# A change to a kernel

A Trainium2 kernel in raw Bass. Each change is traced through the code before it is run; then its result is given, and at the end why.

## The inputs

From the reference program:

~~~python
kernel_name = 'mk_adaln_attn_ffn_d1_seqx_r8_6bf23b'
~~~

The reference program's inputs, by name, type and shape:

~~~text
x: float32 [2, 512, 128]
cond_8: float32 [2, 8]
L0_cond_W_up: float32 [8, 256, 128]
L0_cond_b_up: float32 [8, 256]
L0_cond_W_gate: float32 [8, 256, 128]
L0_cond_b_gate: float32 [8, 256]
L0_cond_W_down: float32 [8, 128, 256]
L0_cond_b_down: float32 [8, 128]
L0_attn_Wq: float32 [128, 128]
L0_attn_bq: float32 [128]
L0_attn_Wk: float32 [128, 128]
L0_attn_bk: float32 [128]
L0_attn_Wv: float32 [128, 128]
L0_attn_bv: float32 [128]
L0_attn_Wo: float32 [128, 128]
L0_attn_bo: float32 [128]
L0_attn_conv_w: float32 [16, 16, 3]
L0_attn_conv_b: float32 [16]
L0_cond2_W_base: float32 [128, 128]
L0_cond2_b_base: float32 [128]
L0_cond2_As: float32 [8, 16, 128]
L0_cond2_Bs: float32 [8, 128, 16]
L0_ffn_wg: float32 [128, 8]
L0_ffn_w1: float32 [8, 128, 512]
L0_ffn_b1: float32 [8, 512]
L0_ffn_w2: float32 [8, 512, 128]
L0_ffn_b2: float32 [8, 128]
~~~

## The kernel

This version passes the check below. Parts that the changes do not touch are left out, as marked.

~~~python
import numpy as np
import concourse.bass as bass
from concourse import mybir
from contextlib import ExitStack
B, S, C = 2, 512, 128
H, DH, TAPS = 16, 8, 3
E, HE, HID = 8, 256, 512
T = B * S
NT = T // 128
QT = S // 128
G = 4
NG = H // G
U = G * QT
RING = 8
AHEAD = 4
TURN = 10
TILE = (0, 1, 3, 2, 1, 0, 3, 2)
AT_PE = {(0, 5): 12, (0, 10): 0, (0, 12): 2, (0, 14): 3, (1, 1): 6, (1, 3): 1, (NG - 1, 10): 4,
         (NG - 1, 13): 5}
AT_ACT = {(0, 11): 0, (0, 13): 2, (0, 15): 3, (NG - 1, 11): 4, (NG - 1, 14): 5}
AT_DVE = {(0, 6): 12, (0, 15): 3, (1, 2): 6, (1, 4): 1, (1, 9): 8, (NG - 1, 10): 9, (NG - 1, 12): 10,
          (NG - 1, 14): 5}
CAP = T // E
VW = 32
NJ = HID // 128
BQ, BK, BO, BB, CW = 0, 1, 2, 3, 4
CB = CW + H * TAPS
B1 = CB + H
WG = B1 + E * NJ
LW = WG + E
BV = LW + B
NCOLS = BV + C
WU, EB = 0, HE
WGT = EB + 5
WD = WGT + HE
EW = WD + 2 * C
ID, TRI, IO8, IP, IOTA = 0, 128, 256, 264, 272
NCONST = IOTA + E * CAP
def build(nc, cond, wexp, xT, wqkvo, lora, cols, b2row, w1, w2, consts, blank, out, swap, table):
    f32, f32r = mybir.dt.float32, mybir.dt.float32r
    u32 = mybir.dt.uint32
    ALU, ACT, AX = mybir.AluOpType, mybir.ActivationFunctionType, mybir.AxisListType
    with ExitStack() as ctx:
        def sb(name, shape, dt=f32):
            return ctx.enter_context(nc.sbuf_tensor(name, shape, dt))
        def sem(name):
            return ctx.enter_context(nc.semaphore(name))
        banks = [ctx.enter_context(nc.psum_tensor(n, [128, 512], f32))
                 for n in ("sc0", "sc1", "sc2", "sc3", "tp0", "tp1", "pvbank", "misc")]
        SC, TP, PV, MISC = banks[0:4], banks[4:6], banks[6], banks[7]
        FRONT = [banks[0:4], banks[4:8]]
        condS = sb("condS", [1, B * E])
        cmax = sb("cmax", [1, B * 8])
        cidx = sb("cidx", [1, B * 8], u32)
        we = sb("we", [128, B, EW])
        hb = sb("hb", [128, B, 2])
# ... lines 57 to 66 left out
        w2s = sb("w2s", [128, E, NJ, C])
        cst = sb("cst", [128, NCONST])
        ones = sb("ones", [128, 128])
        ones_r = sb("ones_r", [128, 128], f32r)
        tri_r = sb("tri_r", [128, 128], f32r)
        ident = cst[:, ID:ID + 128]
        RAW = sb("RAW", [128, S])
        yT = sb("yT", [128, B, S])
# ... lines 75 to 77 left out
        V = sb("V", [128, B, QT, H, DH])
# ... lines 79 to 90 left out
        PT = sb("PT", [128, 16 * S])
        rec = sb("rec", [128, QT, 2, G // 2])
        O = sb("O", [128, QT, C])
        OT = sb("OT", [128, S])
        q32 = [RAW, OT]
        x1T, zT = yT[:, 0, :], yT[:, 1, :]
        X1 = sb("X1", [128, NT, C])
        Zh = sb("Zh", [128, NT, C], f32r)
        Zl = sb("Zl", [128, NT, C], f32r)
        lg = sb("lg", [128, QT, E])
        es = sb("es", [128, QT, E])
        eq = sb("eq", [128, QT, E])
        mask = sb("mask", [128, NT, E], f32r)
        r1 = sb("r1", [128, 7, QT])
        slot = sb("slot", [128, NT])
        entry = sb("entry", [128, NT, 2])
        at_row = sb("at_row", [128, NT], u32)
        held = sb("held", [128, E, 2])
        to_row = sb("to_row", [128, E], u32)
        D = sb("D", [128, NT, T], f32r)
        flat = PT[:, :]
        half, cross_words = 8 * S, 4 * QT * 96
        PTA = flat[:, 0:half].rearrange("p (g k c) -> p g k c", g=G, k=QT)
        PTB = flat[:, half:half + 2 * cross_words].rearrange("p (w i k c) -> p w i k c", w=2, k=QT, i=4)
        PTC = flat[:, half + 2 * cross_words:16 * S].rearrange("p (w k c) -> p w k c", w=2, k=QT)
        staging = w2s[:, :, :, :].rearrange("p e j c -> p (e j c)")
        TB = staging[:, 0:2 * cross_words].rearrange("p (w i k c) -> p w i k c", w=2, k=QT, i=4)
        PTX = staging[:, cross_words:cross_words + 2048].rearrange("p (h k c) -> p h k c", h=2, k=QT)
        Ub = [[flat[:, (4 * b + i) * 512:(4 * b + i + 1) * 512] for i in range(2)] for b in range(B)]
        Tb = [[flat[:, (4 * b + 2 + i) * 512:(4 * b + 3 + i) * 512] for i in range(2)] for b in range(B)]
        Sb_ = [[flat[:, 4096 + (4 * b + i) * 512:4096 + (4 * b + i + 1) * 512] for i in range(2)] for b in range(B)]
        Hb = [[flat[:, 4096 + (4 * b + 2 + i) * 512:4096 + (4 * b + 3 + i) * 512] for i in range(2)] for b in range(B)]
        DT = flat[:, 0:1024]
        HT = [flat[:, 1024 + 512 * i:1536 + 512 * i].rearrange("p (j s) -> p j s", j=NJ) for i in range(2)]
        EO = flat[:, 2048:3072].rearrange("p (e m) -> p e m", e=E)
        EOg = flat[:, 3072:4096].rearrange("p (e m) -> p e m", e=E)
        STAGE_BANK = [[MISC] * 8, [TP[0], SC[2], SC[3], TP[1], MISC, PV, SC[2], TP[0]]]
        names = """spare cond cmax cidx up0 up1 down0 down1 xt0 xt1 wq lora cols b2 w1 w2 cst outd
            hb bsc ones kpad vpad wefmm wefe
            mlp ut sm hm ymm yev qmm kmm vmm qev qhi qlo kev vev
            cw ac d kc hi lo sc mx ex tp tpx eva evx tb tm0 tm1 ts0 ts1 vst pv raw
            otr rcp on o2t ote wo x1 xtr xte zmm zte ztr zhi zlo lgm nl nla nr msk cum
            slt gm wzm wze disp0 dsp dtea dted onr k0 kl0 eo hmm heva hevd eom
            blank dump tix tid tabw tabr six eog add""".split()
        s = {n: sem("s_" + n) for n in names}
        block = ctx.enter_context(nc.Block())
        def last_pair(b, g, u):
            return b == B - 1 and isinstance(g, int) and g == NG - 1 and u >= U // 2
        def by_blocks(b, g, u):
            return u % 8 in (0, 3, 5) and not last_pair(b, g, u)
        def tile_of(b, g, u):
            return u % QT if last_pair(b, g, u) else TILE[u % 8]
        def by_pe(b, g, u):
            at = u % 8 // 2 if last_pair(b, g, u) else (None, 0, 1, None, 2, None, 3, 4)[u % 8]
            return 10 * (NG * b + g) + 5 * (u // 8) + at
        def nth_blocks(b, g, u):
            return 6 * (NG * b + g) + 3 * (u // 8) + (0, 3, 5).index(u % 8)
        @block.sync
        def _(sp):
            sp.dma_start(condS[:, :], cond).then_inc(s["cond"], 16)
            sp.dma_start(xTs[:, 0:S], xT[:, 0:S]).then_inc(s["xt0"], 16)
            sp.wait_ge(s["cidx"], B)
            for b in range(B):
                e = sp.value_load(cidx[0:1, 8 * b:8 * b + 1], min_val=0, max_val=E - 1)
                for part, at, end in (("up", 0, WGT), ("down", WGT, EW)):
                    sp.dma_start(we[:, b:b + 1, at:end], wexp[bass.ds(e, 1), :, at:end]
                                 .rearrange("e p n -> p e n")).then_inc(s[f"{part}{b}"], 16)
                if b == 0:
                    sp.dma_start(xTs[:, S:T], xT[:, S:T]).then_inc(s["xt1"], 16)
            sp.dma_start(cst[:, :], consts).then_inc(s["cst"], 16)
            sp.dma_start(w1s[:, :, :], w1).then_inc(s["w1"], 16)
            sp.dma_start(b2s[:, :], b2row).then_inc(s["b2"], 16)
            sp.dma_start(table, blank).then_inc(s["blank"], 16)
            sp.dma_start(out[T:2 * T, :].rearrange("(p a) c -> p (a c)", p=128), xT).then_inc(s["dump"], 16)
            def cross(pair, w, gi):
                sp.wait_ge(s["tb"], 3 * pair + 3)
                sp.wait_ge(s["pv"], pair)
                sp.dma_start(swap[:, w, :, :], TB[:, w, :, :, :].rearrange("p i k c -> p i (k c)"))\
                    .then_inc(s[f"ts{w}"], 16)
                sp.wait_ge(s[f"ts{w}"], 16 * gi + 16)
                by_source = swap.rearrange("(i p) w j n -> p w j i n", i=4)
                for j in range(4):
                    sp.dma_start(PTB[32 * j:32 * j + 32, w, :, :, :].rearrange("p i k c -> p i (k c)"),
                                 by_source[:, w, j, :, :]).then_inc(s[f"tm{w}"], 16)
            with sp.Fori(0, B * NG - 1) as g:
                for w in range(2):
                    cross(2 * g + w, w, g)
            cross(2 * (B * NG - 1), 0, B * NG - 1)
            sp.wait_ge(s["pv"], 4 * NG + 2)
            sp.dma_start(w2s[:, :, :, :], w2).then_inc(s["w2"], 16)
            rows = out[0:T, :].rearrange("(t p) c -> p t c", p=128)
            for b in range(B):
                sp.wait_ge(s["xte"], b + 1)
                sp.dma_start(rows[:, QT * b:QT * (b + 1), :], X1[:, QT * b:QT * (b + 1), :]).then_inc(s["outd"], 16)
            sp.wait_ge(s["tabw"], 16 * NT)
            sp.dma_start(held[:, :, :], table[E:, :].rearrange("(p e) c -> p e c", e=E)).then_inc(s["tabr"], 16)
            sp.wait_ge(s["outd"], 16 * B)
            sp.wait_ge(s["dump"], 16)
            sp.wait_ge(s["add"], 16 * E)
        @block.gpsimd
        def _(pool):
            pool.memset(ones[:, :], 1.0).then_inc(s["ones"], 1)
            for b in range(B):
                pool.memset(Kp[:, b, 0:1], 0.0).then_inc(s["kpad"], 1)
                pool.memset(Kp[:, b, S + 1:S + 2], 0.0).then_inc(s["kpad"], 1)
            pool.memset(Vst[:, :, :, DH:DH + 1], 1.0).then_inc(s["vpad"], 1)
            pool.memset(Vst[:, :, :, DH + 1:VW], 0.0).then_inc(s["vpad"], 1)
            pool.wait_ge(s["cols"], 16)
            def fetch_taps(hd, o, n):
                src = col[:, CW + TAPS * o:CW + TAPS * (o + 1)] if isinstance(o, int) else \
                    col[:, bass.ds(CW + TAPS * o, TAPS)]
                if not isinstance(hd, int) or hd > 1:
                    pool.wait_ge(s["d"], hd - 1)
                pool.tensor_copy(cwS[:, n, :], src).then_inc(s["cw"], 1)
            def low_half(hd, n):
                pool.wait_ge(s["cw"], hd + 2)
                pool.wait_ge(s["hi"], hd + 1)
                pool.tensor_tensor(Kl[:, n, :], kc[:, n, :], Kh[:, n, :].bitcast(f32), ALU.subtract)\
                    .then_inc(s["lo"], 1)
            def outer_taps(hd, b, n):
                pool.tensor_scalar(ta[:, :], Kp[:, b, 0:S], cwS[:, n, 0:1], 1.0, ALU.mult, ALU.mult)\
                    .then_inc(s["ac"], 1)
                pool.tensor_scalar(tc_[:, :], Kp[:, b, 2:S + 2], cwS[:, n, 2:3], 1.0, ALU.mult, ALU.mult)\
                    .then_inc(s["ac"], 1)
                pool.wait_ge(s["ac"], 2 * hd)
                if not isinstance(hd, int) or hd >= 2:
                    pool.wait_ge(s["kc"], hd - 1)
                pool.tensor_tensor(td[:, n, :], ta[:, :], tc_[:, :], ALU.add).then_inc(s["d"], 1)
            pool.wait_ge(s["kpad"], 2 * B)
            fetch_taps(1, 1, 1)
# ... lines 221 to 230 left out
            def group(b, g):
                for j in range(G):
                    hd = H * b + G * g + j
                    o = G * g + j + 4
                    over = isinstance(g, int) and o >= H
                    if isinstance(g, int) and hd + 4 >= B * H:
                        if hd + 2 < B * H:
                            pool.wait_ge(s["hi"], hd + 3)
                            pool.tensor_tensor(Kl[:, j % 2, :], kc[:, j % 2, :], Kh[:, j % 2, :].bitcast(f32),
                                               ALU.subtract).then_inc(s["lo"], 1)
                        continue
                    fetch_taps(hd + 4, o - H if over else o, j % 2)
                    low_half(hd + 2, j % 2)
                    outer_taps(hd + 4, b + 1 if over else b, j % 2)
            for b in range(B):
                with pool.Fori(0, NG - 1) as g:
                    group(b, g)
                group(b, NG - 1)
            pool.wait_ge(s["cst"], 16)
            pool.tensor_copy(entry[:, :, 0], cst[:, IP:IP + NT]).then_inc(s["tid"], 1)
            pool.wait_ge(s["tid"], 1)
            pool.wait_ge(s["blank"], 16)
            for b in range(B):
                pool.wait_ge(s["tix"], b + 1)
                for t in range(QT * b, QT * (b + 1)):
                    pool.indirect_dma_start(table, bass.IndirectOffsetOnAxis(at_row[:, t:t + 1], 0), entry[:, t, :],
                                            None, bounds_check=E * CAP + E - 1, oob_is_err=False)\
                        .then_inc(s["tabw"], 16)
            pool.wait_ge(s["outd"], 16 * B)
            pool.wait_ge(s["dump"], 16)
            pool.wait_ge(s["six"], 1)
            for e in range(E):
                pool.wait_ge(s["eog"], e + 1)
                pool.indirect_dma_start(out, bass.IndirectOffsetOnAxis(to_row[:, e:e + 1], 0), EOg[:, e, :], None,
                                        bounds_check=2 * T - 1, oob_is_err=True, compute_op=ALU.add)\
                    .then_inc(s["add"], 16)
        @block.scalar
        def _(act):
            act.dma_start(col[:, :], cols).then_inc(s["cols"], 16)
            act.dma_start(lo_w[:, :, :], lora).then_inc(s["lora"], 16)
            act.dma_start(wq[:, :, :], wqkvo).then_inc(s["wq"], 16)
            act.wait_ge(s["spare"], 1)
            act.activation(spare[:, 2:3], spare[:, 0:1], ACT.Copy).then_inc(s["ex"], 1)
            act.activation(spare[:, 3:4], spare[:, 1:2], ACT.Copy).then_inc(s["eva"], 1)
            for b in range(B):
                act.wait_ge(s["hb"], b + 1)
                for i in range(2):
                    act.wait_ge(s["mlp"], 4 * b + i + 1)
# ... lines 279 to 282 left out
            def y(b):
                act.wait_ge(s["ymm"], b + 1)
                act.activation(yT[:, b, :], FRONT[b][0][:, :], ACT.Identity, bias=we[:, b, EB + 4:EB + 5])\
                    .then_inc(s["yev"], 1)
            def keys(b):
                act.wait_ge(s["kmm"], b + 1)
                act.activation(Kp[:, b, 1:S + 1], FRONT[b][1][:, :], ACT.Identity, bias=col[:, BK:BK + 1])\
                    .then_inc(s["kev"], 1)
            def high_queries(b):
                act.wait_ge(s["qev"], b + 1)
                act.activation(Qh[:, b, :], q32[b][:, :], ACT.Copy).then_inc(s["qhi"], 1)
            def high_first(hd):
                act.wait_ge(s["kc"], hd + 1)
                act.activation(Kh[:, hd, :], kc[:, hd, :], ACT.Copy).then_inc(s["hi"], 1)
# ... lines 297 to 303 left out
            def high_half(hd, n):
                act.wait_ge(s["kc"], hd + 1)
                act.wait_ge(s["sc"], QT * (hd - 1))
                act.activation(Kh[:, n, :], kc[:, n, :], ACT.Copy).then_inc(s["hi"], 1)
            def exp(n, k):
                act.wait_ge(s["mx"], n + 2)
                act.activation(Pb[:, k, :], Pb[:, k, :], ACT.Exp, bias=nbias[:, k:k + 1], scale=-1.0)\
                    .then_inc(s["ex"], 1)
            def stage_values(b, g):
                act.wait_ge(s["pv"], 2 * (NG * b + g) + 1)
                src = V[:, b, :, bass.ds(G * g, G), :] if not isinstance(g, int) else \
                    V[:, b, :, G * g:G * g + G, :]
                act.activation(Vst[:, :, :, 0:DH], src, ACT.Copy).then_inc(s["vst"], 1)
            def after(b, k):
                tiles = slice(QT * b, QT * (b + 1))
                bank = STAGE_BANK[b][k]
                by_token = bank[:, :].rearrange("p (t m) -> p t m", t=QT)
# ... lines 321 to 326 left out
                elif k == 3:
                    act.wait_ge(s["nl"], b + 1)
                    act.activation(es[:, :, :], lg[:, :, :], ACT.Exp).then_inc(s["nla"], 1)
                elif k == 4:
                    act.wait_ge(s["xtr"], b + 1)
                    act.activation(X1[:, tiles, :], by_token, ACT.Copy).then_inc(s["xte"], 1)
                elif k == 5:
                    act.wait_ge(s["ztr"], b + 1)
                    act.activation(Zh[:, tiles, :], by_token, ACT.Copy).then_inc(s["zhi"], 1)
            def unit(b, g, u):
                n = U * (NG * b + g) + u
# ... lines 338 to 365 left out
            act.wait_ge(s["ones"], 1)
            act.wait_ge(s["cst"], 16)
            act.activation(ones_r[:, :], ones[:, :], ACT.Copy).then_inc(s["onr"], 1)
            act.activation(tri_r[:, :], cst[:, TRI:TRI + 128], ACT.Copy).then_inc(s["onr"], 1)
            with act.Fori(0, NG - 1) as g:
                for u in range(TURN, U + TURN):
# ... lines 372 to 380 left out
            def hidden(e):
                act.wait_ge(s["hmm"], e + 1)
                if e >= 2:
                    act.wait_ge(s["eom"], e - 1)
                for j in range(NJ):
                    act.activation(HT[0][:, j, :], SC[2][:, j * 128:(j + 1) * 128], ACT.Relu,
                                   bias=col[:, B1 + NJ * e + j:B1 + NJ * e + j + 1]).then_inc(s["heva"], 1)
# ... lines 388 to 390 left out
        def _(dve):
# ... lines 392 to 405 left out
            for b in range(B):
                dve.tensor_scalar(bs[:, b, :], lo_w[:, 1, :], col[:, LW + b:LW + b + 1], 2.0,
                                  ALU.mult, ALU.mult).then_inc(s["bsc"], 1)
            for b in range(B):
                dve.wait_ge(s[f"up{b}"], 16)
                dve.tensor_scalar(hb[:, b, :], we[:, b, EB:EB + 2], 0.5, None, ALU.mult).then_inc(s["hb"], 1)
                dve.wait_ge(s["wefmm"], B)
                dve.tensor_tensor(weff[:, b, :], MISC[:, b * C:(b + 1) * C], lo_w[:, 2, :], ALU.add)\
                    .then_inc(s["wefe"], 1)
            def middle_tap(hd, b, o, n):
                at = CW + TAPS * o + 1
                w = col[:, at:at + 1] if isinstance(o, int) else col[:, bass.ds(at, 1)]
                dve.wait_ge(s["d"], hd)
                if not isinstance(hd, int) or hd > 2:
                    dve.wait_ge(s["lo"], hd - 2)
                elif hd == 2:
                    dve.wait_ge(s["kl0"], 1)
                dve.scalar_tensor_tensor(kc[:, n, :], Kp[:, b, 1:S + 1], w, td[:, n, :], ALU.mult, ALU.add)\
                    .then_inc(s["kc"], 1)
            for b in range(B):
                for i in range(2):
                    dve.wait_ge(s["ut"], 4 * b + 2 * i + 2)
                    dve.scalar_tensor_tensor(Sb_[b][i], Tb[b][i], 1.0, Ub[b][i], ALU.add, ALU.mult)\
                        .then_inc(s["sm"], 1)
                for i in range(2):
                    dve.wait_ge(s["sm"], 2 * b + i + 1)
                    dve.wait_ge(s["mlp"], 4 * b + 3 + i)
                    dve.scalar_tensor_tensor(Hb[b][i], FRONT[b][2 + i][:, :], we[:, b, EB + 2 + i:EB + 3 + i],
                                             Sb_[b][i], ALU.add, ALU.mult).then_inc(s["hm"], 1)
            def queries(b):
                dve.wait_ge(s["qmm"], b + 1)
                dve.tensor_scalar(q32[b][:, :], FRONT[b][2][:, :], col[:, BQ:BQ + 1], -float(DH) ** -0.5,
                                  ALU.add, ALU.mult).then_inc(s["qev"], 1)
            def low_queries(b):
                dve.wait_ge(s["qhi"], b + 1)
                dve.tensor_tensor(Ql[:, b, :], q32[b][:, :], Qh[:, b, :].bitcast(f32), ALU.subtract)\
                    .then_inc(s["qlo"], 1)
            def values(b):
                dve.wait_ge(s["vmm"], b + 1)
                bv = col[:, BV:BV + C].rearrange("p (a c) -> p a c", a=1).broadcast_to([128, QT, C])
                dve.tensor_tensor(V[:, b, :, :, :].rearrange("p k h d -> p k (h d)"),
                                  FRONT[b][3][:, :].rearrange("p (k c) -> p k c", k=QT), bv, ALU.add)\
                    .then_inc(s["vev"], 1)
            def first_head():
                dve.wait_ge(s["kev"], 1)
                dve.wait_ge(s["kpad"], 2 * B)
                dve.tensor_scalar(kw[:, :], Kp[:, 0, 0:S], col[:, CW:CW + 1], None, ALU.mult).then_inc(s["k0"], 1)
                queries(0)
                dve.wait_ge(s["k0"], 1)
                dve.scalar_tensor_tensor(kv[:, :], Kp[:, 0, 2:S + 2], col[:, CW + 2:CW + 3], kw[:, :],
                                         ALU.mult, ALU.add).then_inc(s["k0"], 1)
                dve.wait_ge(s["k0"], 2)
                dve.scalar_tensor_tensor(kc[:, 0, :], Kp[:, 0, 1:S + 1], col[:, CW + 1:CW + 2], kv[:, :],
                                         ALU.mult, ALU.add).then_inc(s["kc"], 1)
            first_head()
            low_queries(0)
# ... lines 462 to 465 left out
            def maximum(n, k, o):
                cb = col[:, CB + o:CB + o + 1] if isinstance(o, int) else col[:, bass.ds(CB + o, 1)]
                dve.wait_ge(s["sc"], n + 1)
                dve.tensor_scalar(Pb[:, k, :], SC[k % 4][:, :], cb, None, ALU.subtract, ALU.min,
                                  accum_out=nbias[:, k:k + 1]).then_inc(s["mx"], 1)
            def raw_out(b, g):
                dve.wait_ge(s["pv"], 2 * (NG * b + g) + 1)
                dve.wait_ge(s["otr"], NG * b + g)
                dve.tensor_copy(RAW[:, :], PV[:, :]).then_inc(s["raw"], 1)
            def normalise(b, g):
# ... lines 476 to 482 left out
                else:
                    dst = O[:, :, bass.ds(G * DH * (g - 1), G * DH)]
                for i in range(2):
                    r = rec[:, :, i, :].rearrange("p t (j a) -> p t j a", a=1).broadcast_to([128, QT, 2, DH])
                    o = dst.rearrange("p t (i j d) -> p t i j d", i=2, j=2)[:, :, i, :, :]
                    dve.tensor_tensor(o, t[:, :, i, :, 0:DH], r, ALU.mult).then_inc(s["on"], 1)
            def over_experts(a):
                return a.rearrange("p (t a) -> p t a", a=1).broadcast_to([128, QT, E])
            io8 = cst[:, IO8:IO8 + E].rearrange("p (a e) -> p a e", a=1).broadcast_to([128, QT, E])
            lmax, ssum, rs, gmax, idx, pos, s1 = (r1[:, i, :] for i in range(7))
            def after(b, k):
                tiles = slice(QT * b, QT * (b + 1))
                bank = MISC if k > 7 else STAGE_BANK[b][k]
                n = [9 * b + (6 if k == 6 else 0)]
                def step(ins):
                    n[0] += 1
                    ins.then_inc(s["nr"], 1)
                    dve.wait_ge(s["nr"], n[0])
                if k == 12:
                    dve.wait_ge(s["wzm"], 1)
                    dve.tensor_copy(wz[:, :, :], bank[:, 0:B * C].rearrange("p (b m) -> p b m", b=B))\
                        .then_inc(s["wze"], 1)
                    dve.tensor_scalar(bz[:, :], bank[:, B * C:B * C + B], col[:, BB:BB + 1], None, ALU.add)\
                        .then_inc(s["wze"], 1)
                elif k == 1:
                    dve.wait_ge(s["wo"], b + 1)
                    dve.scalar_tensor_tensor(x1T, bank[:, :], col[:, BO:BO + 1], xTs[:, S * b:S * (b + 1)],
                                             ALU.add, ALU.add).then_inc(s["x1"], 1)
                elif k == 5:
                    dve.wait_ge(s["zhi"], b + 1)
                    dve.tensor_tensor(Zl[:, tiles, :], bank[:, :].rearrange("p (t m) -> p t m", t=QT),
                                      Zh[:, tiles, :].bitcast(f32), ALU.subtract).then_inc(s["zlo"], 1)
                elif k == 3:
                    L = bank[:, 0:QT * E].rearrange("p (t e) -> p t e", e=E)
                    dve.wait_ge(s["lgm"], b + 1)
                    step(dve.tensor_reduce(lmax, L, AX.X, ALU.max))
                    dve.tensor_tensor(lg[:, :, :], L, over_experts(lmax), ALU.subtract).then_inc(s["nl"], 1)
                    dve.wait_ge(s["nla"], b + 1)
                    dve.tensor_reduce(gmax, es[:, :, :], AX.X, ALU.max).then_inc(s["gm"], 1)
                    step(dve.tensor_reduce(ssum, es[:, :, :], AX.X, ALU.add))
                    step(dve.reciprocal(rs, ssum))
                    dve.tensor_tensor(es[:, :, :], es[:, :, :], over_experts(rs), ALU.mult).then_inc(s["gm"], 1)
                    dve.wait_ge(s["gm"], 3 * b + 1)
                    dve.tensor_tensor(entry[:, tiles, 1], gmax, rs, ALU.mult).then_inc(s["gm"], 1)
                    dve.wait_ge(s["gm"], 3 * b + 3)
                    step(dve.tensor_tensor(eq[:, :, :], es[:, :, :], over_experts(entry[:, tiles, 1]), ALU.is_equal))
                    step(dve.scalar_tensor_tensor(eq[:, :, :], eq[:, :, :], -float(E), io8, ALU.mult, ALU.add))
                    step(dve.tensor_reduce(idx, eq[:, :, :], AX.X, ALU.min))
                    dve.scalar_tensor_tensor(mask[:, tiles, :], io8, -float(E), over_experts(idx),
                                             ALU.add, ALU.is_equal).then_inc(s["msk"], 1)
                elif k == 6:
                    dve.wait_ge(s["cum"], b + 1)
                    cum = bank[:, 64:64 + QT * E].rearrange("p (t e) -> p t e", e=E)
                    step(dve.tensor_tensor(eq[:, :, :], cum, mask[:, tiles, :].bitcast(f32), ALU.mult))
                    step(dve.tensor_reduce(pos, eq[:, :, :], AX.X, ALU.add))
                    step(dve.scalar_tensor_tensor(s1, idx, float(CAP), pos, ALU.mult, ALU.add))
                    dve.scalar_tensor_tensor(slot[:, tiles], pos, float(CAP), s1, ALU.is_le, ALU.mult)\
                        .then_inc(s["slt"], 1)
                    dve.scalar_tensor_tensor(at_row[:, tiles], pos, float(E), idx, ALU.mult, ALU.add)\
                        .then_inc(s["tix"], 1)
                elif k in (8, 9, 10, 11):
                    t = QT * b + k - 8
                    dve.wait_ge(s["slt"], b + 1)
                    dve.tensor_scalar(D[:, t, :], cst[:, IOTA:IOTA + T], slot[:, t:t + 1], None, ALU.is_equal)\
                        .then_inc(s["disp0"], 1)
            def unit(b, g, u):
                n = U * (NG * b + g) + u
                m, j = u + AHEAD, u // QT
                if not (isinstance(g, int) and b + g == 0):
                    if u == 8:
                        raw_out(b, g)
# ... lines 554 to 601 left out
            for u in range(TURN, 2 * U):
                unit(0, NG - 2 + u // U, u % U)
            dve.wait_ge(s["cst"], 16)
            for u in range(NG * U):
                unit(1, u // U, u % U)
            dve.wait_ge(s["pv"], 4 * NG + 1)
            dve.wait_ge(s["otr"], B * NG)
            dve.tensor_copy(RAW[:, 0:384], PV[:, 0:384]).then_inc(s["raw"], 1)
            dve.wait_ge(s["pv"], 4 * NG + 2)
            dve.tensor_copy(RAW[:, 384:512], SC[3][:, 0:128]).then_inc(s["raw"], 1)
            normalise(1, NG)
            after(0, 11)
            for k in (1, 3, 5, 6, 8, 9, 10, 11):
                after(1, k)
            dve.wait_ge(s["dsp"], 2)
            dve.tensor_copy(DT[:, 512:1024], SC[1][:, :]).then_inc(s["dted"], 1)
            dve.wait_ge(s["b2"], 16)
            def weighted(e):
                dve.wait_ge(s["eo"], e + 1)
                dve.tensor_scalar(EOg[:, e, :], EO[:, e, :], held[:, e, 1:2], None, ALU.mult).then_inc(s["eog"], 1)
            for e in range(E):
                if e % 2 == 0:
                    dve.wait_ge(s["hmm"], e + 2)
                    if e >= 2:
                        dve.wait_ge(s["eom"], e)
                    for j in range(NJ):
                        at = B1 + NJ * (e + 1) + j
                        dve.tensor_scalar(HT[1][:, j, :], SC[3][:, j * 128:(j + 1) * 128],
                                          col[:, at:at + 1], 0.0, ALU.add, ALU.max).then_inc(s["hevd"], 1)
                dve.wait_ge(s["eom"], e + 1)
                dve.tensor_tensor(EO[:, e, :], TP[e % 2][:, 0:C], b2s[:, e * C:(e + 1) * C], ALU.add)\
                    .then_inc(s["eo"], 1)
                if e == 1:
                    dve.wait_ge(s["tabr"], 16)
                    dve.tensor_scalar(to_row[:, :], held[:, :, 0], -1.0, None, ALU.add).then_inc(s["six"], 1)
                    weighted(0)
                if e > 0:
                    weighted(e)
        @block.tensor
        def _(pe):
            def keep_busy(bank, n):
                for _ in range(n):
                    pe.matmul(bank[:, 0:128], ones[:, :], ones[:, :], start=True, stop=True)
            pe.wait_ge(s["ones"], 1)
            keep_busy(SC[0], 10)
            pe.wait_ge(s["lora"], 16)
            for b in range(B):
                pe.wait_ge(s["bsc"], b + 1)
                pe.matmul(MISC[:, b * C:(b + 1) * C], lo_w[:, 0, :], bs[:, b, :], start=True, stop=True)\
                    .then_inc(s["wefmm"], 1)
            for b in range(B):
                pe.wait_ge(s[f"xt{b}"], 16)
                pe.wait_ge(s[f"up{b}"], 16)
                for i in range(4):
# ... lines 656 to 660 left out
                    pe.matmul(FRONT[b][i][:, :], we[:, b, at:at + 128], xTs[:, S * b:S * (b + 1)],
                              start=True, stop=True).then_inc(s["mlp"], 1)
            pe.wait_ge(s["wq"], 16)
            def gated(b):
                pe.wait_ge(s["ut"], 4 * b + 2)
                for i in range(2):
                    pe.wait_ge(s["hm"], 2 * b + i + 1)
                    mm = pe.matmul(FRONT[b][0][:, :], we[:, b, WD + i * C:WD + (i + 1) * C], Hb[b][i],
                                   start=(i == 0), stop=(i == 1))
                mm.then_inc(s["ymm"], 1)
            def project(b):
                bank = FRONT[b]
                pe.wait_ge(s["yev"], b + 1)
                pe.matmul(bank[1][:, :], wq[:, 1, :], yT[:, b, :], start=True, stop=True).then_inc(s["kmm"], 1)
                pe.matmul(bank[2][:, :], wq[:, 0, :], yT[:, b, :], start=True, stop=True).then_inc(s["qmm"], 1)
                for k in range(QT):
                    mm = pe.matmul(bank[3][:, k * 128:(k + 1) * 128], yT[:, b, k * 128:(k + 1) * 128], wq[:, 2, :],
                                   start=True, stop=True)
                mm.then_inc(s["vmm"], 1)
            gated(0)
# ... lines 681 to 683 left out
            def scores(n, hd, b, u, q):
                k = u % 4
                qh, ql = Qh[:, b, q * 128:(q + 1) * 128], Ql[:, b, q * 128:(q + 1) * 128]
                h2 = (u // QT) % 2
                if u % QT == 0:
                    pe.wait_ge(s["hi"], hd + 1)
                    pe.wait_ge(s["lo"], hd)
                pe.wait_ge(s["mx"], n - 2)
                pe.matmul(SC[k][:, :], ql, Kh[:, h2, :], start=True, stop=False)
                pe.matmul(SC[k][:, :], qh, Kl[:, h2, :], start=False, stop=False)
                pe.matmul(SC[k][:, :], qh, Kh[:, h2, :], start=False, stop=True).then_inc(s["sc"], 1)
            def outputs(pair, w, gi):
                pe.wait_ge(s["eva"], 5 * pair + 6)
# ... lines 697 to 717 left out
            def last_outputs(l):
                bank = (PV[:, 256:384], SC[3][:, 0:128])[l]
                pe.wait_ge(s["evx"], 3 + l)
                pe.wait_ge(s["eva"], 10 * B * NG - 1 + l)
                for k in range(QT):
                    for f in range(2):
                        for i in range(2):
                            at = 32 * (2 * f + i)
                            x = (PTX[:, i, k], PTA[:, 2 + i, k])[f][:, 128 * l:128 * l + 128]
                            mm = pe.matmul(bank[at:at + VW, :], Vst[:, k, 2 + i, :], x,
                                           start=(k == 0), stop=(k == QT - 1))
                mm.then_inc(s["pv"], 1)
            def turn(bank, src, name):
                for q in range(QT):
                    mm = pe.transpose(bank[:, q * 128:(q + 1) * 128], src(q), ident)
                mm.then_inc(s[name], 1)
            def by_token(b, g):
                pe.wait_ge(s["on"], 2 * (NG * b + g) - 1)
                if b:
                    pe.wait_ge(s["x1" if g else "wze"], 1 if g else 2)
                pe.wait_ge(s["vev"], B)
                pe.wait_ge(s["raw"], NG * b + g + 1)
                turn(MISC, lambda j: RAW[:, j * 128:(j + 1) * 128], "otr")
            def project_x(b):
                if b == 0:
                    pe.wait_ge(s["ote"], b + 1)
                pe.matmul(STAGE_BANK[b][2][:, :], weff[:, b, :], xTs[:, S * b:S * (b + 1)], start=True, stop=False)
            def after(b, k):
                bank = MISC if k > 7 else STAGE_BANK[b][k]
# ... lines 747 to 756 left out
                elif k == 1:
                    if b == 0:
                        pe.wait_ge(s["slt"], 1)
                    pe.wait_ge(s["ote"], b + 1)
                    pe.matmul(bank[:, :], wq[:, 3, :], OT[:, :], start=True, stop=True).then_inc(s["wo"], 1)
                elif k == 2:
                    if b == 0:
                        project_x(b)
                    pe.wait_ge(s["ote"], b + 1)
                    pe.wait_ge(s["wze"], 2)
                    pe.matmul(bank[:, :], wz[:, b, :], OT[:, :], start=False, stop=True).then_inc(s["zmm"], 1)
                elif k == 3:
                    pe.wait_ge(s["zte"], b + 1)
# ... lines 770 to 778 left out
                elif k == 5:
                    if b == 0:
                        pe.wait_ge(s["xte"], 1)
                    turn(bank, lambda q: zT[:, q * 128:(q + 1) * 128], "ztr")
                elif k == 6:
# ... lines 784 to 829 left out
            for k in range(AHEAD):
# ... lines 831 to 835 left out
                pe.matmul(SC[k][:, :], qh, Kl[:, 0, :], start=False, stop=False)
                pe.matmul(SC[k][:, :], qh, Kh[:, 0, :], start=False, stop=True).then_inc(s["sc"], 1)
            pe.wait_ge(s["cst"], 16)
            pe.transpose(TP[0][:, 0:128], ones[:, :], ident).then_inc(s["tp"], 1)
            pe.transpose(TP[0][:, 128:256], ones[:, :], ident).then_inc(s["pv"], 1)
# ... lines 841 to 855 left out
            def dispatch(t, h):
                pe.wait_ge(s["disp0"], t + 1)
                pe.matmul(SC[h][:, :], Zl[:, t, :], D[:, t, 512 * h:512 * (h + 1)], start=(t == 0), stop=False)
                mm = pe.matmul(SC[h][:, :], Zh[:, t, :], D[:, t, 512 * h:512 * (h + 1)],
                               start=False, stop=(t == NT - 1))
                if t == NT - 1:
                    mm.then_inc(s["dsp"], 1)
            pe.wait_ge(s["mx"], U * NG * B + 1)
# ... lines 864 to 884 left out
            keep_busy(TP[0], 3)
            for t in range(QT, NT):
                for h in range(2):
                    dispatch(t, h)
            def up(e):
                pe.wait_ge(s["dtea" if e < E // 2 else "dted"], 1)
                if e >= 2:
                    pe.wait_ge(s[("heva", "hevd")[e % 2]], NJ * (e // 2))
                for j in range(NJ):
                    mm = pe.matmul(SC[2 + e % 2][:, j * 128:(j + 1) * 128], w1s[:, e, j * 128:(j + 1) * 128],
                                   DT[:, e * CAP:(e + 1) * CAP], start=True, stop=True)
                mm.then_inc(s["hmm"], 1)
            def down(e):
                if e >= 2:
                    pe.wait_ge(s["eo"], e - 1)
                bank = TP[e % 2][:, 0:C]
                for j in range(NJ):
                    pe.wait_ge(s[("heva", "hevd")[e % 2]], NJ * (e // 2) + j + 1)
                    mm = pe.matmul(bank, HT[e % 2][:, j, :], w2s[:, e, j, :], start=(j == 0), stop=(j == NJ - 1))
                mm.then_inc(s["eom"], 1)
# ... lines 905 to 912 left out
def kernel(**a):
    import concourse.bacc as bacc
    from concourse.bass_utils import run_bass_kernel_spmd
    a = {k: np.asarray(v) for k, v in a.items()}
    f = np.float32
    p = "L0_cond_"
    parts = [a[p + "W_up"].transpose(0, 2, 1),
             a[p + "b_up"].reshape(E, 2, 128).transpose(0, 2, 1),
             a[p + "b_gate"].reshape(E, 2, 128).transpose(0, 2, 1),
             a[p + "b_down"].reshape(E, C, 1),
             a[p + "W_gate"].transpose(0, 2, 1),
             a[p + "W_down"].transpose(0, 2, 1).reshape(E, 2, 128, C).transpose(0, 2, 1, 3).reshape(E, 128, 2 * C)]
    q = "L0_attn_"
    cols = [a[q + "bq"].reshape(C, 1), a[q + "bk"].reshape(C, 1), a[q + "bo"].reshape(C, 1),
            a["L0_cond2_b_base"].reshape(C, 1),
            np.repeat(a[q + "conv_w"].transpose(1, 0, 2), DH, axis=0).reshape(C, H * TAPS),
            np.repeat(a[q + "conv_b"].reshape(1, H), 128, axis=0),
            a["L0_ffn_b1"].reshape(E * NJ, 128).T, a["L0_ffn_wg"],
            np.repeat(a["cond_8"], 16, axis=1).T, np.repeat(a[q + "bv"].reshape(1, C), 128, axis=0)]
    lane = np.arange(128)
    consts = np.concatenate([
        np.eye(128), lane[:, None] <= lane[None, :],
        np.repeat((np.arange(E) + E)[None], 128, axis=0),
        1 + lane[:, None] + CAP * np.arange(E)[None],
        np.repeat(1 + np.arange(E * CAP)[None], 128, axis=0)], axis=1).astype(f)
    arrays = {
        "cond": a["cond_8"].reshape(1, B * E),
        "wexp": np.concatenate(parts, axis=2),
        "xT": a["x"].reshape(T, C).T,
        "wqkvo": np.stack([a[q + n].T for n in ("Wq", "Wk", "Wv", "Wo")]
                          + [a[q + "Wo"]], axis=1),
        "lora": np.stack([a["L0_cond2_As"].reshape(128, C),
                          a["L0_cond2_Bs"].transpose(0, 2, 1).reshape(128, C), a["L0_cond2_W_base"].T], axis=1),
        "cols": np.concatenate(cols, axis=1),
        "b2row": np.repeat(a["L0_ffn_b2"].reshape(1, E * C), 128, axis=0),
        "w1": a["L0_ffn_w1"].transpose(1, 0, 2),
        "w2": a["L0_ffn_w2"].reshape(E, NJ, 128, C).transpose(2, 0, 1, 3),
        "consts": consts,
        "blank": np.stack([1 + T + np.concatenate([np.arange(E), (lane[:, None] + CAP * np.arange(E)[None])
                                                   .reshape(-1)]), np.zeros(E * CAP + E)], axis=1).astype(f),
    }
    arrays = {"in_" + k: np.ascontiguousarray(v) for k, v in arrays.items()}
    nc = bacc.Bacc("TRN2", target_bir_lowering=False, num_devices=1)
    args = [nc.dram_tensor(k, v.shape, mybir.dt.from_np(v.dtype), kind="ExternalInput").ap()
            for k, v in arrays.items()]
    out = nc.dram_tensor("out", (2 * T, C), mybir.dt.float32, kind="ExternalOutput").ap()
    swap = nc.dram_tensor("swap", (128, 2, 4, 384), mybir.dt.float32, kind="Internal").ap()
    table = nc.dram_tensor("table", (E * CAP + E, 2), mybir.dt.float32, kind="Internal").ap()
    build(nc, *args, out, swap, table)
    r = run_bass_kernel_spmd(nc, [arrays], core_ids=[0])
    return r.results[0]["out"][:T].reshape(B, S, C)
~~~

## The check

Each version is built for the chip and then run in the instruction-level simulator with its race detector on. The run must end, and the outputs must be finite and agree with the reference within bounds. A version can fail by a data race, a semaphore race, a deadlock, NaN or inf, wrong values, a read of memory that it has not written, or a refusal by the build. The simulator fills memory that was never written with NaN and refuses most reads of bytes that still belong to an earlier tile.

## Change 1, to the kernel above

~~~diff
--- before.py
+++ after.py
@@ -103,10 +103,8 @@
         mask = sb("mask", [128, NT, E], f32r)
         r1 = sb("r1", [128, 7, QT])
         slot = sb("slot", [128, NT])
-        entry = sb("entry", [128, NT, 2])
+        gval = sb("gval", [128, NT])
         at_row = sb("at_row", [128, NT], u32)
-        held = sb("held", [128, E, 2])
-        to_row = sb("to_row", [128, E], u32)
         D = sb("D", [128, NT, T], f32r)
         flat = PT[:, :]
         half, cross_words = 8 * S, 4 * QT * 96
@@ -123,7 +121,8 @@
         DT = flat[:, 0:1024]
         HT = [flat[:, 1024 + 512 * i:1536 + 512 * i].rearrange("p (j s) -> p j s", j=NJ) for i in range(2)]
         EO = flat[:, 2048:3072].rearrange("p (e m) -> p e m", e=E)
-        EOg = flat[:, 3072:4096].rearrange("p (e m) -> p e m", e=E)
+        taken = flat[:, 3072:4096].rearrange("p (t m) -> p t m", t=NT)
+        OUT = flat[:, 4096:5120].rearrange("p (t m) -> p t m", t=NT)
         STAGE_BANK = [[MISC] * 8, [TP[0], SC[2], SC[3], TP[1], MISC, PV, SC[2], TP[0]]]
         names = """spare cond cmax cidx up0 up1 down0 down1 xt0 xt1 wq lora cols b2 w1 w2 cst outd
             hb bsc ones kpad vpad wefmm wefe
@@ -131,7 +130,7 @@
             cw ac d kc hi lo sc mx ex tp tpx eva evx tb tm0 tm1 ts0 ts1 vst pv raw
             otr rcp on o2t ote wo x1 xtr xte zmm zte ztr zhi zlo lgm nl nla nr msk cum
             slt gm wzm wze disp0 dsp dtea dted onr k0 kl0 eo hmm heva hevd eom
-            blank dump tix tid tabw tabr six eog add""".split()
+            blank tix eow got0 got1 got2 got3 got4 got5 got6 got7 fo""".split()
         s = {n: sem("s_" + n) for n in names}
         block = ctx.enter_context(nc.Block())
         def last_pair(b, g, u):
@@ -160,8 +159,7 @@
             sp.dma_start(cst[:, :], consts).then_inc(s["cst"], 16)
             sp.dma_start(w1s[:, :, :], w1).then_inc(s["w1"], 16)
             sp.dma_start(b2s[:, :], b2row).then_inc(s["b2"], 16)
-            sp.dma_start(table, blank).then_inc(s["blank"], 16)
-            sp.dma_start(out[T:2 * T, :].rearrange("(p a) c -> p (a c)", p=128), xT).then_inc(s["dump"], 16)
+            sp.dma_start(table[0:1, :], blank).then_inc(s["blank"], 16)
             def cross(pair, w, gi):
                 sp.wait_ge(s["tb"], 3 * pair + 3)
                 sp.wait_ge(s["pv"], pair)
@@ -178,15 +176,14 @@
             cross(2 * (B * NG - 1), 0, B * NG - 1)
             sp.wait_ge(s["pv"], 4 * NG + 2)
             sp.dma_start(w2s[:, :, :, :], w2).then_inc(s["w2"], 16)
-            rows = out[0:T, :].rearrange("(t p) c -> p t c", p=128)
-            for b in range(B):
-                sp.wait_ge(s["xte"], b + 1)
-                sp.dma_start(rows[:, QT * b:QT * (b + 1), :], X1[:, QT * b:QT * (b + 1), :]).then_inc(s["outd"], 16)
-            sp.wait_ge(s["tabw"], 16 * NT)
-            sp.dma_start(held[:, :, :], table[E:, :].rearrange("(p e) c -> p e c", e=E)).then_inc(s["tabr"], 16)
-            sp.wait_ge(s["outd"], 16 * B)
-            sp.wait_ge(s["dump"], 16)
-            sp.wait_ge(s["add"], 16 * E)
+            for e in range(E):
+                sp.wait_ge(s["eo"], e + 1)
+                sp.dma_start(table[1 + CAP * e:1 + CAP * (e + 1), :], EO[:, e, :]).then_inc(s["eow"], 16)
+            rows = out.rearrange("(t p) c -> p t c", p=128)
+            for t, end in ((0, 3), (3, 6), (6, NT)):
+                sp.wait_ge(s["fo"], end)
+                sp.dma_start(rows[:, t:end, :], OUT[:, t:end, :]).then_inc(s["outd"], 16)
+            sp.wait_ge(s["outd"], 16 * 3)
         @block.gpsimd
         def _(pool):
             pool.memset(ones[:, :], 1.0).then_inc(s["ones"], 1)
@@ -246,24 +243,13 @@
                 with pool.Fori(0, NG - 1) as g:
                     group(b, g)
                 group(b, NG - 1)
-            pool.wait_ge(s["cst"], 16)
-            pool.tensor_copy(entry[:, :, 0], cst[:, IP:IP + NT]).then_inc(s["tid"], 1)
-            pool.wait_ge(s["tid"], 1)
             pool.wait_ge(s["blank"], 16)
-            for b in range(B):
-                pool.wait_ge(s["tix"], b + 1)
-                for t in range(QT * b, QT * (b + 1)):
-                    pool.indirect_dma_start(table, bass.IndirectOffsetOnAxis(at_row[:, t:t + 1], 0), entry[:, t, :],
-                                            None, bounds_check=E * CAP + E - 1, oob_is_err=False)\
-                        .then_inc(s["tabw"], 16)
-            pool.wait_ge(s["outd"], 16 * B)
-            pool.wait_ge(s["dump"], 16)
-            pool.wait_ge(s["six"], 1)
-            for e in range(E):
-                pool.wait_ge(s["eog"], e + 1)
-                pool.indirect_dma_start(out, bass.IndirectOffsetOnAxis(to_row[:, e:e + 1], 0), EOg[:, e, :], None,
-                                        bounds_check=2 * T - 1, oob_is_err=True, compute_op=ALU.add)\
-                    .then_inc(s["add"], 16)
+            pool.wait_ge(s["tix"], B)
+            pool.wait_ge(s["eow"], 16 * E)
+            for t in range(NT):
+                pool.indirect_dma_start(taken[:, t, :], None, table,
+                                        bass.IndirectOffsetOnAxis(at_row[:, t:t + 1], 0),
+                                        bounds_check=E * CAP, oob_is_err=True).then_inc(s[f"got{t}"], 16)
         @block.scalar
         def _(act):
             act.dma_start(col[:, :], cols).then_inc(s["cols"], 16)
@@ -523,9 +509,9 @@
                     step(dve.reciprocal(rs, ssum))
                     dve.tensor_tensor(es[:, :, :], es[:, :, :], over_experts(rs), ALU.mult).then_inc(s["gm"], 1)
                     dve.wait_ge(s["gm"], 3 * b + 1)
-                    dve.tensor_tensor(entry[:, tiles, 1], gmax, rs, ALU.mult).then_inc(s["gm"], 1)
+                    dve.tensor_tensor(gval[:, tiles], gmax, rs, ALU.mult).then_inc(s["gm"], 1)
                     dve.wait_ge(s["gm"], 3 * b + 3)
-                    step(dve.tensor_tensor(eq[:, :, :], es[:, :, :], over_experts(entry[:, tiles, 1]), ALU.is_equal))
+                    step(dve.tensor_tensor(eq[:, :, :], es[:, :, :], over_experts(gval[:, tiles]), ALU.is_equal))
                     step(dve.scalar_tensor_tensor(eq[:, :, :], eq[:, :, :], -float(E), io8, ALU.mult, ALU.add))
                     step(dve.tensor_reduce(idx, eq[:, :, :], AX.X, ALU.min))
                     dve.scalar_tensor_tensor(mask[:, tiles, :], io8, -float(E), over_experts(idx),
@@ -538,7 +524,7 @@
                     step(dve.scalar_tensor_tensor(s1, idx, float(CAP), pos, ALU.mult, ALU.add))
                     dve.scalar_tensor_tensor(slot[:, tiles], pos, float(CAP), s1, ALU.is_le, ALU.mult)\
                         .then_inc(s["slt"], 1)
-                    dve.scalar_tensor_tensor(at_row[:, tiles], pos, float(E), idx, ALU.mult, ALU.add)\
+                    dve.scalar_tensor_tensor(at_row[:, tiles], pos, float(CAP), s1, ALU.is_le, ALU.mult)\
                         .then_inc(s["tix"], 1)
                 elif k in (8, 9, 10, 11):
                     t = QT * b + k - 8
@@ -616,9 +602,6 @@
             dve.wait_ge(s["dsp"], 2)
             dve.tensor_copy(DT[:, 512:1024], SC[1][:, :]).then_inc(s["dted"], 1)
             dve.wait_ge(s["b2"], 16)
-            def weighted(e):
-                dve.wait_ge(s["eo"], e + 1)
-                dve.tensor_scalar(EOg[:, e, :], EO[:, e, :], held[:, e, 1:2], None, ALU.mult).then_inc(s["eog"], 1)
             for e in range(E):
                 if e % 2 == 0:
                     dve.wait_ge(s["hmm"], e + 2)
@@ -631,12 +614,10 @@
                 dve.wait_ge(s["eom"], e + 1)
                 dve.tensor_tensor(EO[:, e, :], TP[e % 2][:, 0:C], b2s[:, e * C:(e + 1) * C], ALU.add)\
                     .then_inc(s["eo"], 1)
-                if e == 1:
-                    dve.wait_ge(s["tabr"], 16)
-                    dve.tensor_scalar(to_row[:, :], held[:, :, 0], -1.0, None, ALU.add).then_inc(s["six"], 1)
-                    weighted(0)
-                if e > 0:
-                    weighted(e)
+            for t in range(NT):
+                dve.wait_ge(s[f"got{t}"], 16)
+                dve.scalar_tensor_tensor(OUT[:, t, :], taken[:, t, :], gval[:, t:t + 1], X1[:, t, :],
+                                         ALU.mult, ALU.add).then_inc(s["fo"], 1)
         @block.tensor
         def _(pe):
             def keep_busy(bank, n):
@@ -948,16 +929,15 @@
         "w1": a["L0_ffn_w1"].transpose(1, 0, 2),
         "w2": a["L0_ffn_w2"].reshape(E, NJ, 128, C).transpose(2, 0, 1, 3),
         "consts": consts,
-        "blank": np.stack([1 + T + np.concatenate([np.arange(E), (lane[:, None] + CAP * np.arange(E)[None])
-                                                   .reshape(-1)]), np.zeros(E * CAP + E)], axis=1).astype(f),
+        "blank": np.zeros((1, C), f),
     }
     arrays = {"in_" + k: np.ascontiguousarray(v) for k, v in arrays.items()}
     nc = bacc.Bacc("TRN2", target_bir_lowering=False, num_devices=1)
     args = [nc.dram_tensor(k, v.shape, mybir.dt.from_np(v.dtype), kind="ExternalInput").ap()
             for k, v in arrays.items()]
-    out = nc.dram_tensor("out", (2 * T, C), mybir.dt.float32, kind="ExternalOutput").ap()
+    out = nc.dram_tensor("out", (T, C), mybir.dt.float32, kind="ExternalOutput").ap()
     swap = nc.dram_tensor("swap", (128, 2, 4, 384), mybir.dt.float32, kind="Internal").ap()
-    table = nc.dram_tensor("table", (E * CAP + E, 2), mybir.dt.float32, kind="Internal").ap()
+    table = nc.dram_tensor("table", (E * CAP + 1, C), mybir.dt.float32, kind="Internal").ap()
     build(nc, *args, out, swap, table)
     r = run_bass_kernel_spmd(nc, [arrays], core_ids=[0])
-    return r.results[0]["out"][:T].reshape(B, S, C)
+    return r.results[0]["out"].reshape(B, S, C)
~~~

### Trace

1. The diff, hunk by hunk.
 - Buffers: `entry`, `held`, `to_row` go; `gval` [128, 8] comes. `EOg` is replaced by `taken` (words 3072:4096 of `PT`), and `OUT` takes words 4096:5120.
 - Semaphores: `dump tid tabw tabr six eog add` go; `eow got0..got7 fo` come.
 - SP: blank goes into `table[0:1]`; the X1 store and the table load go; eight stores of `EO` into `table` and three stores of `OUT` come.
 - Pool: eight gathers from `table` into `taken` replace the scatters and the accumulating DMAs.
 - DVE: `gval` replaces `entry[:, :, 1]`, `at_row` has a new formula, `weighted` is replaced by eight final multiply-adds.
 - Host: `blank` is (1, C), `out` is (T, C), `table` is (1025, C).

2. Space and names. `entry`, `held`, `to_row` took 64 + 64 + 32 bytes per partition, and `gval` takes 32, so SBUF shrinks. The semaphore list comes to 108 names against the 256 on the core, of which some are reserved. `PT` has 8192 words, so 5120 is inside it.

3. Index arithmetic. `pos` sums `cum * mask`, and TRI is `lane[:, None] <= lane[None, :]`, an inclusive count, so `pos` starts at 1. `idx` is the minimum of e for the chosen expert and e + 8 for the others, so it is e. `s1 = idx * 128 + pos`. The new line gives `(pos <= 128) * s1`.
 - Expert 0, first token: row 1. The SP store for e=0 fills rows `1 + 0 : 129`, and row 1 is EO partition 0.
 - Expert 3, pos 5: row 389. The store for e=3 starts at 385, so partition 4 lands in 389.
 - Expert 7, pos 128: row 1024, the last row of 1025.
 - pos 129: row 0, which is the zero row.
 Does EO's partition mean the slot? `down` has `HT[e % 2][:, j, :]` as the stationary operand, whose columns are slots, so output partitions are slots. `D` compares IOTA = 1 + column with `slot`, so DT column s1 - 1 belongs to that token. The numbering agrees.

4. Are all table rows written before they are read? Row 0 comes from `blank`, and rows 1..1024 from eight stores of 128. An empty slot has a zero D column, so EO there is a finite expert output of zeros. Each SP store waits `eo` at e + 1. Pool waits `blank` 16, `tix` 2 and `eow` 128. Eight DMAs share `eow`, but the only wait is for the full sum, 8 * 16, so no partial count can satisfy it. The Trainium skill's DMA page warns about exactly such partial counts; here none is used.

5. The gather. Output `taken[:, t, :]` is [128, 128], the source is `table` with 128-word rows, and the offset is a u32 [128, 1] column. `bounds_check=E * CAP` is 1024, the highest row, as the old call gave rows - 1. No index exceeds it. The argument order (out, out offset, in, in offset) fits. It is issued from Pool, and no transpose, cast or accumulate occurs. `at_row` for t=0..3 is written with the first `tix`, t=4..7 with the second, and both are counted.

6. Are bytes under `taken` free? They belonged to `PTA` g=3. The last readers are PE matmuls in `last_outputs`, which raise `pv`; DVE waits `4 * NG + 2` = 18. Does 18 include them? One comes from the opening transpose, 15 are left for pairs 0..14, and two come from `last_outputs`: 18. DVE then produces `eo`, SP waits `eo`, and Pool waits `eow`, so the gather follows. DT, HT and EO occupy 0:3072 and do not overlap.

7. Are bytes under `OUT` free? Words 4096:5120 lie in `PTB[:, 0]` (4096:5632). The last write there is `cross(2 * (B * NG - 1), 0, ...)`, pair 14, read by PE for pair 14 before `last_outputs`. The wait on `tm0` is in the left-out lines of `outputs`, so it is not quoted; the data had to be present for the passing version's values. DVE has waited `pv` 18, and PE matmuls complete in program order. Early front users, `Sb_` and `Hb`, precede `ymm`. `PTC` begins at 7168. No overlap remains.

8. The final DVE loop. For t=0: `wait got0 >= 16`, one DMA on that semaphore. It reads `taken`, `gval[:, 0:1]`, `X1[:, 0, :]`, all in SBUF fp32, and writes `OUT`. For t=5 it is the same with `got5`, for t=7 `got7`. `gval` is written with the third `gm` of each b; `dve.wait_ge(s["gm"], 3 * b + 3)` for b=1 is 6, and covers both halves.

9. Who orders `X1`? ACT writes it and raises `xte`; the SP waits on `xte` that preceded its read are removed, and the printed DVE code waits on no `xte`. Is the read unordered? In ACT's stage order k=4 writes `X1` and k=5 writes `Zh` with `zhi`. DVE's k=5 has `dve.wait_ge(s["zhi"], b + 1)`, for b=1 a wait of 2. ACT's queue is strict FIFO by the Trainium skill's PSUM page. Further, later ACT work raises `heva`, which PE's `down` awaits before `eom`, and DVE waits `eom` for each expert. This relies on an earlier ACT instruction having completed when a later one signals. The skill's warning on same-engine read-after-write concerns a consumer started behind the producer without any semaphore; here the consumer is on another engine, behind several later completions. The call order of ACT's k=4 and k=5 is partly left out, so the distance is not fully visible, though `heva` work comes at the end of the program. No unordered access follows from the printed lines.

10. `gval` in place of `entry`: `over_experts(gval[:, tiles])` splits a [128, 4] slice into [128, 4, 1] and broadcasts, which the contiguous slice permits. The equality uses the same value that is written, so `idx` is unchanged.

11. The two adjacent DVE writes `slot` and `at_row` both read `pos` and `s1`, each closed by `step`. Neither reads the other. u32 output of values up to 1024 is exact.

12. Output stores. SP waits `fo` 3, 6, 8 and stores tiles 0:3, 3:6, 6:8, which cover 8 tiles. `outd` ends at 48, waited once. Row t * 128 + p matches X1's tiling, and the host reshapes (1024, 128) to (2, 512, 128). All rows are written.

13. Removed waits and deadlock. SP issues w2 after `pv` 18, before any `eo` wait, so `down` gets its weights. The chain is DVE `eo` → SP `eow` → Pool `got` → DVE `fo` → SP `outd`. DVE reaches the `got` waits only after all eight `eo`. PE needs `eo` e - 1, raised inside the DVE loop. Nothing loops back. `six`, `tabr`, `eog`, `add` have no printed user left, and `cst` on Pool was needed only for `entry`.

14. Weighing. The arithmetic gives X1 + gval * expert output, and X1 alone for dropped tokens, as before. The riskiest access is DVE's read of `X1` without `xte`, closed by `dve.wait_ge(s["zhi"], b + 1)` and `dve.wait_ge(s["eom"], e + 1)` through ACT's order; if it failed it would be a data race. Second is `OUT` over `PTB`, closed by the `pv` wait of 18. The forecast is a pass.

Verdict before the run: it passes the check (chance of passing: 84 in 100).

### Result

The version passed the check. It also gave the right result on a Trainium2 chip.

## Why change 1 passed

A near version failed with a semaphore race:

~~~text
SemaphoreRace: DVE (I-2019) waits for semaphore $199 s_got >= 16, which can be met by Pool (I-462) (incremented it to 16) and also by Pool (I-483) (incremented it to 128): on hardware the wait may pass after either.
~~~

From that version to this one:

~~~diff
--- before.py
+++ after.py
@@ -131,5 +131,5 @@
             otr rcp on o2t ote wo x1 xtr xte zmm zte ztr zhi zlo lgm nl nla nr msk cum
             slt gm wzm wze disp0 dsp dtea dted onr k0 kl0 eo hmm heva hevd eom
-            blank tix eow got fo""".split()
+            blank tix eow got0 got1 got2 got3 got4 got5 got6 got7 fo""".split()
         s = {n: sem("s_" + n) for n in names}
         block = ctx.enter_context(nc.Block())
@@ -250,5 +250,5 @@
                 pool.indirect_dma_start(taken[:, t, :], None, table,
                                         bass.IndirectOffsetOnAxis(at_row[:, t:t + 1], 0),
-                                        bounds_check=E * CAP, oob_is_err=True).then_inc(s["got"], 16)
+                                        bounds_check=E * CAP, oob_is_err=True).then_inc(s[f"got{t}"], 16)
         @block.scalar
         def _(act):
@@ -616,5 +616,5 @@
                     .then_inc(s["eo"], 1)
             for t in range(NT):
-                dve.wait_ge(s["got"], 16 * (t + 1))
+                dve.wait_ge(s[f"got{t}"], 16)
                 dve.scalar_tensor_tensor(OUT[:, t, :], taken[:, t, :], gval[:, t:t + 1], X1[:, t, :],
                                          ALU.mult, ALU.add).then_inc(s["fo"], 1)
~~~

The riskiest point is eight gathers in flight together. Pool issues them in a loop with no wait between them, and DVE consumes `taken[:, t, :]` one tile at a time.

In the passing version each gather ends in `.then_inc(s[f"got{t}"], 16)` and DVE waits `dve.wait_ge(s[f"got{t}"], 16)`. Sixteen can only come from that one DMA.

The near version put all eight on `s["got"]` and waited `16 * (t + 1)`. Its message says that the wait `s_got >= 16`, the one for t=0, can be met by I-462 or by I-483, which brings the count to 128 = 8 * 16. These are likely the first and the last gather.

The rule comes from the message and from the Trainium skill's DMA page. Each of up to 16 engines posts its own +1, so with several DMAs in flight on one semaphore an intermediate count does not say whose data landed.

`eow` is also shared by eight stores, yet stays legal: its only wait is `16 * E` = 128, the full sum. `outd` likewise is waited once, at 48. The `X1` read has no `xte` wait of its own in the printed DVE code; it is ordered through `zhi` and the later `heva`/`eom` chain.

The trace in hindsight. The forecast was right. Step 8 decided it, with "one DMA on that semaphore"; step 4 applied the partial-count rule to `eow`, though step 8 did not spell out what sharing would do.

Recounted: 108 semaphores, `pv` 1 + 15 + 2 = 18, `PTB[:, 0]` at words 4096:5632, last table row 1024, `outd` 3 * 16 = 48.

Step 7 rested partly on left-out lines: the `tm0` wait was inferred from the passing version's values. Step 9 rested on ACT's unseen call order. The run settles both doubts for the simulator, as no race was reported over `OUT` or `X1`. The chip result was right as well, which does not by itself prove those orders.

To carry over. When a change issues several DMAs without waits between them and consumes them one by one, check that each partial wait has its own semaphore. A shared one is safe where the sole wait is for the full sum.
